# Gating of the GCN message and normalisation of the last block's tiles redistributed between the scalar and vector engines

A Trainium2 kernel in raw Bass, reviewed for correctness before it was run.

## The reference

~~~python
import numpy as np
import jax
import jax.numpy as jnp
def _softmax(x, axis=-1):
    return jax.nn.softmax(x, axis=axis)
def _gelu(x):
    return jax.nn.gelu(x, approximate=True)
def _silu(x):
    return jax.nn.silu(x)
def _sigmoid(x):
    return jax.nn.sigmoid(x)
def _layernorm(x, axis=-1, eps=1e-05):
    m = jnp.mean(x, axis=axis, keepdims=True)
    v = jnp.var(x, axis=axis, keepdims=True)
    return (x - m) / jnp.sqrt(v + eps)
def _scatter_add(tgt, idx, src, axis=0):
    return tgt.at[idx].add(src)
def _segment_sum(src, seg, n):
    return jax.ops.segment_sum(src, seg, n)
kernel_name = 'mk_adj_resnorm_d1_adj_r2_368dfd'
def setup_inputs(seed: int=0):
    np.random.seed(seed)
    _w = jnp.asarray
    def _rec_inputs():
        import jax
        import jax.numpy as jnp
        _gk = jax.random.key(seed)
        x = -0.0005963 + 1.001 * jax.random.normal(jax.random.fold_in(_gk, 1), (2048, 256), jnp.float32)
        _a = jax.random.bernoulli(jax.random.fold_in(_gk, 2), 0.0078125, (2048, 2048))
        _a = jnp.logical_or(_a, jnp.swapaxes(_a, -1, -2))
        _a = jnp.logical_or(_a, jnp.eye(2048, dtype=bool))
        _af = _a.astype(jnp.float32)
        adj = _af
        return (x, adj)
    x, adj = _rec_inputs()
    def _L0_gnn_setup():
        import jax, jax.numpy as jnp
        import numpy as np
        N = 3072
        D_IN = 256
        D_OUT = 256
        DENSITY = 0.005
        key = jax.random.key(seed)
        ks = jax.random.split(key, 12)
        x = jax.random.normal(ks[0], (N, D_IN), dtype=jnp.float32)
        adj_a = (jax.random.uniform(ks[1], (N, N)) < DENSITY).astype(jnp.float32)
        adj_b = (jax.random.uniform(ks[2], (N, N)) < DENSITY).astype(jnp.float32)
        W_sa = jax.random.normal(ks[3], (D_IN, D_OUT), dtype=jnp.float32) * (1.414 / np.sqrt(D_IN + D_OUT))
        a_sa = jax.random.normal(ks[4], (1, 2 * D_OUT), dtype=jnp.float32) * (1.414 / np.sqrt(1 + 2 * D_OUT))
        stdv = 1.0 / np.sqrt(D_OUT)
        W_gcnb = jax.random.uniform(ks[5], (D_IN, D_OUT), minval=-stdv, maxval=stdv, dtype=jnp.float32)
        b_gcnb = jax.random.uniform(ks[6], (D_OUT,), minval=-stdv, maxval=stdv, dtype=jnp.float32)
        s = 1.0 / np.sqrt(2 * D_IN)
        Wa = jax.random.uniform(ks[7], (1, 2 * D_IN), minval=-s, maxval=s, dtype=jnp.float32)
        ba = jax.random.uniform(ks[8], (1,), minval=-s, maxval=s, dtype=jnp.float32)
        Wb = jax.random.uniform(ks[9], (1, 2 * D_IN), minval=-s, maxval=s, dtype=jnp.float32)
        bb = jax.random.uniform(ks[10], (1,), minval=-s, maxval=s, dtype=jnp.float32)
        return {'x': x, 'adj_a': adj_a, 'adj_b': adj_b, 'W_sa': W_sa, 'a_sa': a_sa, 'W_gcnb': W_gcnb, 'b_gcnb': b_gcnb, 'Wa': Wa, 'ba': ba, 'Wb': Wb, 'bb': bb}
    _L0_gnn_all = _L0_gnn_setup()
    _L0_gnn_in = {k: v for k, v in _L0_gnn_all.items() if k in ('W_sa', 'a_sa', 'W_gcnb', 'b_gcnb', 'Wa', 'ba', 'Wb', 'bb')}
    del _L0_gnn_all
    return {'x': x, 'adj': adj, 'L0_gnn_W_sa': _L0_gnn_in['W_sa'], 'L0_gnn_a_sa': _L0_gnn_in['a_sa'], 'L0_gnn_W_gcnb': _L0_gnn_in['W_gcnb'], 'L0_gnn_b_gcnb': _L0_gnn_in['b_gcnb'], 'L0_gnn_Wa': _L0_gnn_in['Wa'], 'L0_gnn_ba': _L0_gnn_in['ba'], 'L0_gnn_Wb': _L0_gnn_in['Wb'], 'L0_gnn_bb': _L0_gnn_in['bb']}
def reference(x, adj, L0_gnn_W_sa, L0_gnn_a_sa, L0_gnn_W_gcnb, L0_gnn_b_gcnb, L0_gnn_Wa, L0_gnn_ba, L0_gnn_Wb, L0_gnn_bb):
    import jax
    import jax.numpy as jnp
    def _L0_gnn_ref(x, adj_a, adj_b, W_sa, a_sa, W_gcnb, b_gcnb, Wa, ba, Wb, bb):
        import jax, jax.numpy as jnp
        import numpy as np
        N = 3072
        D_IN = 256
        D_OUT = 256
        DENSITY = 0.005
        type_sum_a = adj_a @ x
        type_sum_b = adj_b @ x
        attn_a = jax.nn.sigmoid(jnp.concatenate([type_sum_a, x], axis=1) @ Wa.T + ba)
        attn_b = jax.nn.sigmoid(jnp.concatenate([type_sum_b, x], axis=1) @ Wb.T + bb)
        h = x @ W_sa
        Hd = h.shape[1]
        s_left = h @ a_sa[0, :Hd]
        s_right = h @ a_sa[0, Hd:]
        scores = s_left[:, None] + s_right[None, :]
        e = jnp.where(adj_a != 0, jnp.exp(-jax.nn.leaky_relu(scores, 0.01)), 0.0)
        attn = e / (jnp.sum(e, axis=1, keepdims=True) + 1e-05)
        x_a = attn @ h
        x_b = adj_b @ (x @ W_gcnb) + b_gcnb
        return jax.nn.sigmoid(attn_a * x_a + attn_b * x_b)
    x = _layernorm(x + _L0_gnn_ref(x, adj, adj, L0_gnn_W_sa, L0_gnn_a_sa, L0_gnn_W_gcnb, L0_gnn_b_gcnb, L0_gnn_Wa, L0_gnn_ba, L0_gnn_Wb, L0_gnn_bb), axis=-1)
    return x
_drawn_inputs = setup_inputs
def setup_inputs(seed=0):
    import zlib
    import numpy as np
    out = dict(_drawn_inputs(seed))
    spreads = {}
    factors = {'L0_gnn_a_sa': 5.401, 'L0_gnn_b_gcnb': 8.0, 'L0_gnn_Wa': 4.394}
    for name, (base, spread) in spreads.items():
        noise = np.random.default_rng([zlib.crc32(name.encode()), seed]).standard_normal(out[name].shape)
        drawn = base * np.exp(spread * noise) if base else spread * noise
        out[name] = jnp.asarray(drawn.astype(out[name].dtype))
    for name, factor in factors.items():
        out[name] = (out[name] * factor).astype(out[name].dtype)
    return out
~~~

## The kernel before

This version passed the check below.

~~~python
from contextlib import ExitStack
import math
import concourse.bass as bass
from concourse import mybir
F32 = mybir.dt.float32
F16 = mybir.dt.float16
BF16 = mybir.dt.bfloat16
ALU = mybir.AluOpType
ACT = mybir.ActivationFunctionType
AX = mybir.AxisListType
MAXABS = bass.bass_isa.ReduceOp.absmax
MAX = bass.bass_isa.ReduceOp.max
P = 128
N = 2048
D = 256
KT = D // P
JT = N // P
IB = 512
NB = N // IB
IT = IB // P
GJ = 4
NG = JT // GJ
RC = 2 * D + 4
HC = D + 1
G0 = D + 2
GC = D + 2
ST = 8
SF = 8
LEAK = 0.01
EPS_SUM = 1e-5
EPS_VAR = 1e-5
S6_AFTER = 3
RELU_AT = (5, 8)
EXP_AT = (7, 10)
CAST_AT = (8, 11)
LOW_AT = (10, 13)
PRE = len(RELU_AT)
TAIL = 7
FSHIFT = 14 * math.log(2.0)
XTOP = 2.0 ** 14
RDOWN = 2.0 ** -21
BIG = 1e30
TINY = 1e-30
UNSCALE = 1.0 / (XTOP * XTOP * RDOWN)
def graph_layer(nc, xT, xrows, adjT, w_rhs, w_small, w_saT, a_cols, b_row, gate_bias, expo, out):
    with ExitStack() as ctx:
        def sb(name, shape, dt):
            return ctx.enter_context(nc.sbuf_tensor(name, shape, dt))
        def psum(name):
            return ctx.enter_context(nc.psum_tensor(name, [P, 512], F32))
        def sem(name):
            return ctx.enter_context(nc.semaphore(name))
        x_t = sb("x_t", [P, KT, N], F32)
        x_parts = sb("x_parts", [P, 2, KT * N], F16)
        x_hi, x_lo = x_parts[:, 0, :], x_parts[:, 1, :]
        w_f = sb("w_f", [P, KT, 2 * D], F32)
        w_hi = sb("w_hi", [P, KT, 2 * D], F16)
        w_lo = sb("w_lo", [P, KT, 2 * D], F16)
        w6 = sb("w6", [P, KT, 6], F32)
        wsat = sb("wsat", [P, KT, D], F32)
        acols = sb("acols", [P, KT, 2], F32)
        ones = sb("ones", [P, P], F32)
        vl_wide = sb("vl_wide", [P, KT, P], F32)
        peaks_x = sb("peaks_x", [P, NB], F32)
        peak_x = sb("peak_x", [P, 1], F32)
        peaks_w = sb("peaks_w", [P, 2], F32)
        peak_w = sb("peak_w", [P, 2], F32)
        top_x = sb("top_x", [P, 1], F32)
        top_w = sb("top_w", [P, 2], F32)
        inv_x = sb("inv_x", [P, 1], F32)
        inv_w = sb("inv_w", [P, 2], F32)
        scale_x = sb("scale_x", [P, 1], F32)
        scale_w = sb("scale_w", [P, 2], F32)
        w6_hi = sb("w6_hi", [P, KT, 6], F16)
        w6_lo = sb("w6_lo", [P, KT, 6], F16)
        unscale6 = sb("unscale6", [P, 1], F32)
        unscale = sb("unscale", [P, 1], F32)
        rscale = sb("rscale", [P, 1], F32)
        s6 = sb("s6", [P, JT, 6], F32)
        nsr = sb("nsr", [P, JT], F32)
        nsr_top = sb("nsr_top", [P, 1], F32)
        shift = sb("shift", [P, 1], F32)
        expo_f = sb("expo_f", [P, JT], F32)
        expo_q = sb("expo_q", [P, 1], F32)
        q = sb("q", [P, JT], F32)
        q_un = sb("q_un", [P, JT], F32)
        zc = sb("zc", [P, JT, 2], F32)
        zbias = sb("zbias", [P, 2], F32)
        bg = sb("bg", [P, D], F32)
        halfpow = sb("halfpow", [P, IT], F32)
        u_f = sb("u_f", [P, JT, 2], F32)
        sl_wide = sb("sl_wide", [P, N], F32)
        adj = sb("adj", [P, NB * JT * IB], F16)
        miss = sb("miss", [P, 2, GJ * IB], BF16)
        f_32 = sb("f_32", [P, SF, IB], F32)
        f_hi = sb("f_hi", [P, ST, IB], F16)
        f_lo = sb("f_lo", [P, ST, IB], F16)
        r_hi = sb("r_hi", [P, JT, RC], F16)
        r_lo = sb("r_lo", [P, JT, RC], F16)
        x_r = sb("x_r", [P, JT, D], F32)
        mix_a, mix_b, mix_c, th = (x_t[:, k, h * IT * D:(h + 1) * IT * D].rearrange("p (t d) -> p t d", t=IT)
                                   for k in range(KT) for h in range(2))
        late = x_parts[:].rearrange("p a b -> p (a b)").bitcast(F32)
        res = late[:, 0:IT * D].rearrange("p (t d) -> p t d", t=IT)
        att_s = late[:, IT * D:IT * (D + GC)].rearrange("p (t d) -> p t d", t=IT)
        gcn_s = late[:, IT * (D + GC):IT * (D + 2 * GC)].rearrange("p (t d) -> p t d", t=IT)
        z = sb("z", [P, IT, 2], F32)
        th_z = sb("th_z", [P, IT, 2], F32)
        gate = sb("gate", [P, IT, 2], F32)
        den = sb("den", [P, IT], F32)
        rden = sb("rden", [P, IT], F32)
        alpha = sb("alpha", [P, IT], F32)
        alpha2 = sb("alpha2", [P, IT], F32)
        beta = sb("beta", [P, IT], F32)
        stats = sb("stats", [P, IT, 6], F32)
        mean2 = sb("mean2", [P, IT], F32)
        spread = sb("spread", [P, IT], F32)
        diff = sb("diff", [P, IT], F32)
        diff2 = sb("diff2", [P, IT], F32)
        mean = sb("mean", [P, IT], F32)
        var_in = sb("var_in", [P, IT], F32)
        mv = sb("mv", [P, IT, 2], F32)
        var_eps = sb("var_eps", [P, IT], F32)
        rstd = sb("rstd", [P, IT], F32)
        nmr = sb("nmr", [P, IT], F32)
        att = [psum(f"att{i}") for i in range(IT)]
        gcn = [psum(f"gcn{i}") for i in range(IT)]
        v_loaded = sem("v_loaded")
        w_loaded = sem("w_loaded")
        misc_loaded = sem("misc_loaded")
        x_loaded = [sem(f"x_loaded{c}") for c in range(NB)]
        peak_parts = sem("peak_parts")
        rows_loaded = sem("rows_loaded")
        adj_dma = [sem(f"adj_dma{i}") for i in range(4)]
        adj_ready = sem("adj_ready")
        ones_set = sem("ones_set")
        v_done = sem("v_done")
        v_copied = sem("v_copied")
        vl_set = sem("vl_set")
        s6_done = sem("s6_done")
        s6_copied = sem("s6_copied")
        sl_done = sem("sl_done")
        sl_copied = sem("sl_copied")
        peak_w_done = sem("peak_w_done")
        peak_x_done = sem("peak_x_done")
        top_w_done = sem("top_w_done")
        top_x_done = sem("top_x_done")
        dve_step = sem("dve_step")
        scale_w_set = sem("scale_w_set")
        scale_x_set = sem("scale_x_set")
        w6_split = sem("w6_split")
        nsr_top_done = sem("nsr_top_done")
        shift_done = sem("shift_done")
        expo_set = sem("expo_set")
        q_done = sem("q_done")
        wh_done = sem("wh_done")
        w_split = sem("w_split")
        xh_done = sem("xh_done")
        xl_done = sem("xl_done")
        r_done = sem("r_done")
        rh_done = sem("rh_done")
        rl_done = sem("rl_done")
        r_cols = sem("r_cols")
        miss_set = sem("miss_set")
        relu_done = sem("relu_done")
        f32_done = sem("f32_done")
        fh_done = sem("fh_done")
        fl_done = sem("fl_done")
        gcn_sums = sem("gcn_sums")
        sums_done = sem("sums_done")
        unit_used = sem("unit_used")
        att_out = sem("att_out")
        gcn_out = sem("gcn_out")
        z_set = sem("z_set")
        thz_done = sem("thz_done")
        gate_set = sem("gate_set")
        mixa_done = sem("mixa_done")
        mixc_done = sem("mixc_done")
        th_done = sem("th_done")
        var_set = sem("var_set")
        rstd_done = sem("rstd_done")
        norm_set = sem("norm_set")
        half_added = sem("half_added")
        mixb_done = sem("mixb_done")
        res_done = sem("res_done")
        stats_done = sem("stats_done")
        res_out = sem("res_out")
        stored = sem("stored")
        block = ctx.enter_context(nc.Block())
        x_hi3 = x_hi.rearrange("p (k i) -> p k i", k=KT)
        x_lo3 = x_lo.rearrange("p (k i) -> p k i", k=KT)
        r_banks = [*att, *gcn[2:]]
        def r_bank(t):
            return r_banks[t % len(r_banks)][:].rearrange("p (h d) -> p h d", h=2)
        def halves(r, t):
            return r[:, t, 0:2 * G0].rearrange("p (h d) -> p h d", h=2)[:, :, 0:D]
        def wait_sums(eng, b, it):
            if it == IT - 1 and not (isinstance(b, int) and b == NB - 1):
                eng.wait_ge(unit_used, b * JT + JT)
            else:
                eng.wait_ge(sums_done, b * (IT - 1) + it + 1)
        @block.sync
        def _(sp):
            sp.dma_start(wsat[:], w_saT).then_inc(v_loaded, 16)
            sp.dma_start(acols[:], a_cols).then_inc(v_loaded, 16)
            sp.dma_start(w6[:, :, 0:4], w_small).then_inc(v_loaded, 16)
            for c in range(NB):
                sp.dma_start(x_t[:, :, c * IB:(c + 1) * IB], xT[:, :, c * IB:(c + 1) * IB]).then_inc(x_loaded[c], 16)
            sp.dma_start(w_f[:], w_rhs).then_inc(w_loaded, 16)
            sp.dma_start(zbias[:], gate_bias.partition_broadcast(P)).then_inc(misc_loaded, 16)
            sp.dma_start(bg[:], b_row.partition_broadcast(P)).then_inc(misc_loaded, 16)
            sp.dma_start(halfpow[:], expo.partition_broadcast(P)).then_inc(misc_loaded, 16)
            sp.wait_ge(adj_ready, NG)
            sp.dma_start(x_r[:], xrows).then_inc(rows_loaded, 16)
            with sp.Fori(0, NB - 1) as b:
                sp.wait_ge(res_out, b * IT + IT)
                sp.dma_start(out[:, bass.ds(b * IT, IT), :],
                             x_r[:, bass.ds(b * IT, IT), :]).then_inc(stored, 16)
            for m in range(JT - IT, JT):
                sp.wait_ge(res_out, m + 1)
                sp.dma_start(out[:, m, :], x_r[:, m, :]).then_inc(stored, 16)
            sp.wait_ge(stored, (NB - 1 + IT) * 16)
        @block.gpsimd
        def _(pool):
            def load_adj(n):
                pool.dma_start(adj[:, n * GJ * IB:(n + 1) * GJ * IB],
                               adjT[:, n * GJ * IB:(n + 1) * GJ * IB]).then_inc(adj_dma[n % 4], 16)
            def landed(n):
                pool.wait_ge(adj_dma[n % 4], 16 * (n // 4 + 1))
                pool.sem_inc(adj_ready, 1)
            pool.wait_ge(peak_x_done, 1)
            nc.gpsimd.partition_all_reduce(top_x[:], peak_x[:], P, MAXABS).then_inc(top_x_done, 1)
            pool.wait_ge(peak_w_done, 1)
            nc.gpsimd.partition_all_reduce(top_w[:], peak_w[:], P, MAXABS).then_inc(top_w_done, 1)
            load_adj(0)
            load_adj(1)
            landed(0)
            pool.wait_ge(nsr_top_done, 1)
            nc.gpsimd.partition_all_reduce(shift[:], nsr_top[:], P, MAX).then_inc(shift_done, 1)
            load_adj(2)
            load_adj(3)
            for n in range(4, NB * NG):
                load_adj(n)
                landed(n - 3)
            for n in range(NB * NG - 3, NB * NG):
                landed(n)
            pool.wait_ge(misc_loaded, 16 * 3)
            with pool.Fori(0, NB - 1) as b:
                pool.wait_ge(var_set, b + 1)
                nc.gpsimd.tensor_tensor(rstd[:], var_eps[:], halfpow[:], ALU.pow).then_inc(rstd_done, 1)
            for it in range(IT):
                pool.wait_ge(var_set, NB + it)
                nc.gpsimd.tensor_tensor(rstd[:, it:it + 1], var_eps[:, it:it + 1], halfpow[:, it:it + 1],
                                        ALU.pow).then_inc(rstd_done, 1)
        @block.scalar
        def _(act):
            def exp_f(p, h, jt):
                act.wait_ge(relu_done, 2 * p + h + 1)
                nc.scalar.activation(f_32[:, jt % SF, :], f_32[:, jt % SF, :], ACT.Exp,
                                     bias=expo_f[:, jt:jt + 1], scale=-(1.0 - LEAK)).then_inc(f32_done, 1)
            def cast_f(p, jt):
                act.wait_ge(f32_done, 2 * p + 2)
                if not isinstance(p, int) or 2 * p >= ST:
                    act.wait_ge(unit_used, 2 * p - ST + 2)
                nc.scalar.copy(f_hi[:, jt % ST:jt % ST + 2, :], f_32[:, jt % SF:jt % SF + 2, :])\
                  .then_inc(fh_done, 1)
            def pair(p, jt):
                exp_f(p, 0, jt)
                exp_f(p, 1, jt + 1)
                if not isinstance(p, int) or p > PRE:
                    cast_f(p - 1, (jt - 2) % JT)
            def sl_copy(c):
                act.wait_ge(sl_done, c + 1)
                nc.scalar.copy(sl_wide[:, c * IB:(c + 1) * IB], att[c][:]).then_inc(sl_copied, 1)
            def x_high(c):
                nc.scalar.activation(x_hi3[:, :, c * IB:(c + 1) * IB], x_t[:, :, c * IB:(c + 1) * IB], ACT.Copy,
                                     scale=scale_x[:]).then_inc(xh_done, 1)
            act.wait_ge(v_done, 1)
            nc.scalar.copy(w6[:, :, 4:6], gcn[0][:, 0:2 * KT].rearrange("p (k c) -> p k c", k=KT))\
              .then_inc(v_copied, 1)
            sl_copy(0)
            act.wait_ge(scale_x_set, 1)
            x_high(0)
            act.wait_ge(scale_w_set, 1)
            for k in range(KT):
                nc.scalar.activation(w_hi[:, k, :], w_f[:, k, :], ACT.Copy,
                                     scale=scale_w[:, 0:1]).then_inc(wh_done, 1)
            x_high(1)
            sl_copy(1)
            x_high(2)
            sl_copy(2)
            x_high(3)
            sl_copy(3)
            for t in range(JT):
                act.wait_ge(r_done, t + 1)
                nc.scalar.activation(halves(r_hi, t), r_bank(t), ACT.Copy, scale=RDOWN).then_inc(rh_done, 1)
                if t == S6_AFTER + 2:
                    act.wait_ge(expo_set, 1)
                    nc.scalar.activation(q[:], s6[:, :, 4], ACT.Exp, bias=expo_q[:], scale=-LEAK).then_inc(q_done, 1)
                if t in EXP_AT:
                    exp_f(EXP_AT.index(t), 0, 2 * EXP_AT.index(t))
                    exp_f(EXP_AT.index(t), 1, 2 * EXP_AT.index(t) + 1)
                if t in CAST_AT:
                    cast_f(CAST_AT.index(t), 2 * CAST_AT.index(t))
            for p in range(PRE, JT // 2):
                pair(p, 2 * p)
                if p < IT + PRE:
                    g = p - PRE
                    act.wait_ge(rows_loaded, 16)
                    nc.scalar.activation(x_r[:, g * IT:(g + 1) * IT, :], x_r[:, g * IT:(g + 1) * IT, :],
                                         ACT.Copy, bias=0.5).then_inc(half_added, 1)
            def sums_copy(b):
                for it in range(IT):
                    wait_sums(act, b, it)
                    nc.scalar.copy(gcn_s[:, it, :], gcn[it][:, 0:GC]).then_inc(gcn_out, 1)
                    nc.scalar.copy(att_s[:, it, 0:HC], att[it][:, 0:HC]).then_inc(att_out, 1)
            def normalise(b):
                act.wait_ge(norm_set, b + 1)
                for it in range(IT):
                    nc.scalar.activation(x_r[:, bass.ds(b * IT + it, 1), :], res[:, it, :], ACT.Identity,
                                         scale=rstd[:, it:it + 1], bias=nmr[:, it:it + 1]).then_inc(res_out, 1)
            def tanh_gates(b):
                act.wait_ge(z_set, b + 1)
                nc.scalar.activation(th_z[:], z[:], ACT.Tanh, scale=0.5).then_inc(thz_done, 1)
            def gated_bias(it, gates):
                act.wait_ge(gate_set, gates)
                nc.scalar.activation(mix_a[:, it, :], bg[:], ACT.Copy,
                                     scale=gate[:, it, 1:2]).then_inc(mixa_done, 1)
            def tanh_mix(b, it):
                act.wait_ge(mixc_done, b * IT + it + 1)
                nc.scalar.activation(th[:, it, :], mix_c[:, it, :], ACT.Tanh, scale=0.5).then_inc(th_done, 1)
            act.wait_ge(misc_loaded, 16 * 3)
            def block_steps(b):
                for h in range(JT // 2):
                    pair(b * (JT // 2) + h, 2 * h)
                    if h == 2:
                        sums_copy(b - 1)
                    if h == 3:
                        tanh_gates(b - 1)
                    if h == 4:
                        for it in range(IT):
                            gated_bias(it, b)
                    if h == 5:
                        for it in range(IT):
                            tanh_mix(b - 1, it)
            with act.Fori(1, NB - 1) as b:
                block_steps(b)
                normalise(b - 1)
            block_steps(NB - 1)
            cast_f(NB * JT // 2 - 1, JT - 2)
            normalise(NB - 2)
            def gate_tanh(it):
                act.wait_ge(z_set, NB + it)
                nc.scalar.activation(th_z[:, it, :], z[:, it, :], ACT.Tanh, scale=0.5).then_inc(thz_done, 1)
            gate_tanh(0)
            gate_tanh(1)
            gated_bias(0, NB)
            for it in range(IT):
                if it + 1 < IT:
                    gated_bias(it + 1, NB + it + 1)
                tanh_mix(NB - 1, it)
                if it + 2 < IT:
                    gate_tanh(it + 2)
        @block.vector
        def _(dve):
            chain = [0]
            def link(ins):
                chain[0] += 1
                ins.then_inc(dve_step, 1)
                dve.wait_ge(dve_step, chain[0])
            def missing(b, g):
                dve.wait_ge(adj_ready, b * NG + g + 1)
                nc.vector.tensor_scalar(miss[:, g % 2, :], adj[:, bass.ds((b * NG + g) * GJ * IB, GJ * IB)],
                                        0.0, BIG, ALU.is_equal, ALU.mult).then_inc(miss_set, 1)
            def masked_relu(n, b, jt):
                dve.wait_ge(miss_set, b * NG + jt // GJ + 1)
                nc.vector.scalar_tensor_tensor(
                    out=f_32[:, jt % SF, :], in0=sl_wide[:, bass.ds(b * IB, IB)], scalar=s6[:, jt, 5:6],
                    in1=miss[:, (jt // GJ) % 2, (jt % GJ) * IB:(jt % GJ + 1) * IB],
                    op0=ALU.add, op1=ALU.max).then_inc(relu_done, 1)
            def low_part(p, jt):
                dve.wait_ge(fh_done, p + 1)
                if not isinstance(p, int) or 2 * p >= ST:
                    dve.wait_ge(unit_used, 2 * p - ST + 2)
                nc.vector.tensor_tensor(f_lo[:, jt % ST:jt % ST + 2, :], f_32[:, jt % SF:jt % SF + 2, :],
                                        f_hi[:, jt % ST:jt % ST + 2, :], ALU.subtract).then_inc(fl_done, 1)
            def relus(p, b, jt):
                if jt % GJ == 0:
                    missing(b, jt // GJ)
                masked_relu(2 * p, b, jt)
                masked_relu(2 * p + 1, b, jt + 1)
            def pair(p, b, jt):
                relus(p, b, jt)
                if not isinstance(p, int) or p >= PRE + 2:
                    low_part(p - 2, (jt - 4) % JT)
            def x_low(c):
                dve.wait_ge(xh_done, c + 1)
                nc.vector.scalar_tensor_tensor(
                    out=x_lo3[:, :, c * IB:(c + 1) * IB], in0=x_t[:, :, c * IB:(c + 1) * IB],
                    scalar=scale_x[:], in1=x_hi3[:, :, c * IB:(c + 1) * IB],
                    op0=ALU.mult, op1=ALU.subtract).then_inc(xl_done, 1)
            nc.vector.memset(ones[:], 1.0).then_inc(ones_set, 1)
            nc.vector.memset(r_hi[:, :, D:D + 2], 1.0).then_inc(r_cols, 1)
            dve.wait_ge(ones_set, 1)
            def peak_of_x(c):
                dve.wait_ge(x_loaded[c], 16)
                nc.vector.tensor_reduce(peaks_x[:, c:c + 1], x_t[:, :, c * IB:(c + 1) * IB], AX.XY, ALU.max,
                                        apply_absolute_value=True).then_inc(peak_parts, 1)
            dve.wait_ge(v_copied, 1)
            for k in range(KT):
                nc.vector.tensor_scalar(vl_wide[:, k, :], ones[:], w6[:, k, 4:5], None,
                                        ALU.mult).then_inc(vl_set, 1)
            nc.vector.tensor_reduce(peaks_w[:, 1:2], w6[:], AX.XY, ALU.max, apply_absolute_value=True)
            for c in range(NB):
                peak_of_x(c)
            dve.wait_ge(peak_parts, NB)
            link(nc.vector.tensor_reduce(peaks_x[:, 0:1], peaks_x[:], AX.X, ALU.max))
            nc.vector.tensor_scalar(peak_x[:], peaks_x[:, 0:1], TINY, None, ALU.max).then_inc(peak_x_done, 1)
            dve.wait_ge(w_loaded, 16)
            link(nc.vector.tensor_reduce(peaks_w[:, 0:1], w_f[:], AX.XY, ALU.max, apply_absolute_value=True))
            nc.vector.tensor_tensor(peak_w[:, 0:1], peaks_w[:, 0:1], peaks_w[:, 1:2], ALU.max)
            nc.vector.tensor_scalar(peak_w[:, 1:2], peaks_w[:, 1:2], TINY, None, ALU.max).then_inc(peak_w_done, 1)
            dve.wait_ge(top_x_done, 1)
            link(nc.vector.reciprocal(inv_x[:], top_x[:]))
            nc.vector.tensor_scalar(scale_x[:], inv_x[:], XTOP, None, ALU.mult).then_inc(scale_x_set, 1)
            dve.wait_ge(top_w_done, 1)
            link(nc.vector.tensor_scalar(top_w[:, 0:1], top_w[:, 0:1], TINY, None, ALU.max))
            link(nc.vector.reciprocal(inv_w[:], top_w[:]))
            nc.vector.tensor_scalar(scale_w[:], inv_w[:], XTOP, None, ALU.mult).then_inc(scale_w_set, 1)
            dve.wait_ge(scale_x_set, 1)
            x_low(0)
            for k in range(KT):
                dve.wait_ge(wh_done, k + 1)
                nc.vector.scalar_tensor_tensor(out=w_lo[:, k, :], in0=w_f[:, k, :], scalar=scale_w[:, 0:1],
                                               in1=w_hi[:, k, :], op0=ALU.mult,
                                               op1=ALU.subtract).then_inc(w_split, 1)
            x_low(1)
            dve.wait_ge(scale_w_set, 1)
            link(nc.vector.tensor_scalar(w6_hi[:], w6[:], scale_w[:, 1:2], None, ALU.mult))
            nc.vector.scalar_tensor_tensor(out=w6_lo[:], in0=w6[:], scalar=scale_w[:, 1:2], in1=w6_hi[:],
                                           op0=ALU.mult, op1=ALU.subtract).then_inc(w6_split, 1)
            nc.vector.tensor_scalar(unscale[:], top_x[:], top_w[:, 0:1], UNSCALE, ALU.mult, ALU.mult)
            nc.vector.tensor_scalar(unscale6[:], top_x[:], top_w[:, 1:2], 1.0 / (XTOP * XTOP), ALU.mult, ALU.mult)
            link(nc.vector.tensor_scalar(rscale[:], scale_x[:], scale_w[:, 0:1], RDOWN, ALU.mult, ALU.mult))
            x_low(2)
            x_low(3)
            def small_columns():
                dve.wait_ge(s6_done, 1)
                nc.vector.tensor_scalar(s6[:], gcn[1][:, 0:JT * 6].rearrange("p (t c) -> p t c", t=JT),
                                        unscale6[:], None, ALU.mult).then_inc(s6_copied, 1)
                dve.wait_ge(s6_copied, 1)
                link(nc.vector.tensor_scalar(nsr[:], s6[:, :, 5], -LEAK, None, ALU.mult))
                nc.vector.tensor_reduce(nsr_top[:], nsr[:], AX.X, ALU.max).then_inc(nsr_top_done, 1)
                link(nc.vector.tensor_scalar(u_f[:], s6[:, :, 0:2], rscale[:], None, ALU.mult))
                link(nc.vector.tensor_copy(r_hi[:, :, G0 + D:G0 + D + 2], u_f[:]))
                nc.vector.tensor_tensor(r_lo[:, :, G0 + D:G0 + D + 2], u_f[:], r_hi[:, :, G0 + D:G0 + D + 2],
                                        ALU.subtract).then_inc(r_cols, 1)
                dve.wait_ge(misc_loaded, 16 * 3)
                for c in range(2):
                    nc.vector.tensor_scalar(zc[:, :, c], s6[:, :, 2 + c], zbias[:, c:c + 1], None, ALU.add)
            def exponents():
                dve.wait_ge(shift_done, 1)
                nc.vector.tensor_scalar(expo_q[:], shift[:], -FSHIFT, None, ALU.add)
                nc.vector.tensor_scalar(expo_f[:], nsr[:], shift[:], FSHIFT, ALU.subtract, ALU.add)\
                  .then_inc(expo_set, 1)
            dve.wait_ge(sl_copied, 1)
            for t in range(JT):
                dve.wait_ge(rh_done, t + 1)
                nc.vector.scalar_tensor_tensor(
                    out=halves(r_lo, t), in0=r_bank(t), scalar=RDOWN,
                    in1=halves(r_hi, t), op0=ALU.mult, op1=ALU.subtract).then_inc(rl_done, 1)
                if t == S6_AFTER:
                    small_columns()
                if t == S6_AFTER + 1:
                    exponents()
                if t in RELU_AT:
                    relus(RELU_AT.index(t), 0, 2 * RELU_AT.index(t))
                if t in LOW_AT:
                    low_part(LOW_AT.index(t), 2 * LOW_AT.index(t))
            dve.wait_ge(q_done, 1)
            nc.vector.tensor_scalar(q_un[:], q[:], unscale[:], None, ALU.mult)
            for p in range(PRE, JT // 2):
                pair(p, 0, 2 * p)
            base = chain[0]
            LINKS = 7
            def block_link(b, k, ins):
                ins.then_inc(dve_step, 1)
                dve.wait_ge(dve_step, base + b * LINKS + k + 1)
            def gates_in(b):
                dve.wait_ge(gcn_out, (b + 1) * IT + IT)
                nc.vector.scalar_tensor_tensor(out=z[:], in0=gcn_s[:, :, D:D + 2], scalar=unscale[:],
                                               in1=zc[:, bass.ds(b * IT, IT), :], op0=ALU.mult,
                                               op1=ALU.add).then_inc(z_set, 1)
                dve.wait_ge(att_out, (b + 1) * IT + IT)
                block_link(b, 0, nc.vector.tensor_tensor(den[:], att_s[:, :, D], q[:, bass.ds(b * IT, IT)],
                                                         ALU.mult))
                block_link(b, 1, nc.vector.tensor_scalar(den[:], den[:], EPS_SUM, None, ALU.add))
                block_link(b, 2, nc.vector.reciprocal(rden[:], den[:]))
                block_link(b, 3, nc.vector.tensor_tensor(alpha[:], rden[:], q_un[:, bass.ds(b * IT, IT)],
                                                         ALU.mult))
            def gates_out(b):
                dve.wait_ge(thz_done, b + 1)
                nc.vector.tensor_scalar(gate[:], th_z[:], 0.5, 0.5, ALU.mult, ALU.add).then_inc(gate_set, 1)
                dve.wait_ge(gate_set, b + 1)
                nc.vector.tensor_scalar(beta[:], gate[:, :, 1], unscale[:], None, ALU.mult)
                block_link(b, 4, nc.vector.tensor_tensor(alpha2[:], alpha[:], gate[:, :, 0], ALU.mult))
            def mix_gcn(b, it, gcn_in):
                dve.wait_ge(mixa_done, b * IT + it + 1)
                nc.vector.scalar_tensor_tensor(out=mix_b[:, it, :], in0=gcn_in, scalar=beta[:, it:it + 1],
                                               in1=mix_a[:, it, :], op0=ALU.mult,
                                               op1=ALU.add).then_inc(mixb_done, 1)
            def mix_att(b, it, att_in):
                dve.wait_ge(mixb_done, b * IT + it + 1)
                nc.vector.scalar_tensor_tensor(out=mix_c[:, it, :], in0=att_in, scalar=alpha2[:, it:it + 1],
                                               in1=mix_b[:, it, :], op0=ALU.mult,
                                               op1=ALU.add).then_inc(mixc_done, 1)
            def residual(b, it):
                dve.wait_ge(th_done, b * IT + it + 1)
                nc.vector.scalar_tensor_tensor(out=res[:, it, :], in0=th[:, it, :], scalar=0.5,
                                               in1=x_r[:, bass.ds(b * IT + it, 1), :], op0=ALU.mult,
                                               op1=ALU.add).then_inc(res_done, 1)
                dve.wait_ge(res_done, b * IT + it + 1)
                nc.vector.bn_stats(stats[:, it, :], res[:, it, :]).then_inc(stats_done, 1)
            def variance(b):
                dve.wait_ge(stats_done, b * IT + IT)
                nc.vector.tensor_tensor(mean2[:], stats[:, :, 1], stats[:, :, 4], ALU.add)
                nc.vector.tensor_tensor(spread[:], stats[:, :, 2], stats[:, :, 5], ALU.add)
                block_link(b, 5, nc.vector.tensor_tensor(diff[:], stats[:, :, 1], stats[:, :, 4], ALU.subtract))
                nc.vector.tensor_scalar(mean[:], mean2[:], 0.5, None, ALU.mult)
                nc.vector.tensor_scalar(var_in[:], spread[:], 1.0 / D, EPS_VAR, ALU.mult, ALU.add)
                block_link(b, 6, nc.vector.tensor_tensor(diff2[:], diff[:], diff[:], ALU.mult))
                nc.vector.scalar_tensor_tensor(out=var_eps[:], in0=diff2[:], scalar=0.25, in1=var_in[:],
                                               op0=ALU.mult, op1=ALU.add).then_inc(var_set, 1)
            def norm_bias(b):
                dve.wait_ge(rstd_done, b + 1)
                nc.vector.scalar_tensor_tensor(out=nmr[:], in0=mean[:], scalar=-1.0, in1=rstd[:], op0=ALU.mult,
                                               op1=ALU.mult).then_inc(norm_set, 1)
            dve.wait_ge(half_added, IT)
            dve.wait_ge(sl_copied, NB)
            def block_steps(b):
                for h in range(JT // 2):
                    pair(b * (JT // 2) + h, b, 2 * h)
                    if h == 3:
                        gates_in(b - 1)
                    if h == 4:
                        gates_out(b - 1)
                    if h == 5:
                        for it in range(IT):
                            mix_gcn(b - 1, it, gcn_s[:, it, 0:D])
                            mix_att(b - 1, it, att_s[:, it, 0:D])
                    if h == 6:
                        for it in range(IT):
                            residual(b - 1, it)
                        variance(b - 1)
            with dve.Fori(1, NB - 1) as b:
                block_steps(b)
                norm_bias(b - 1)
            block_steps(NB - 1)
            norm_bias(NB - 2)
            low_part(NB * JT // 2 - 2, JT - 4)
            low_part(NB * JT // 2 - 1, JT - 2)
            chain[0] = base + (NB - 1) * LINKS
            def mark(ins):
                chain[0] += 1
                ins.then_inc(dve_step, 1)
                return chain[0]
            def gate_input(it):
                dve.wait_ge(gcn_sums, it + 1)
                nc.vector.scalar_tensor_tensor(out=z[:, it, :], in0=gcn[it][:, D:D + 2], scalar=unscale[:],
                                               in1=zc[:, (NB - 1) * IT + it, :], op0=ALU.mult,
                                               op1=ALU.add).then_inc(z_set, 1)
            def gates_of(it):
                dve.wait_ge(thz_done, NB + it)
                nc.vector.tensor_scalar(gate[:, it, :], th_z[:, it, :], 0.5, 0.5, ALU.mult,
                                        ALU.add).then_inc(gate_set, 1)
            def beta_of(it):
                dve.wait_ge(gate_set, NB + it)
                return mark(nc.vector.tensor_scalar(beta[:, it:it + 1], gate[:, it, 1:2], unscale[:], None,
                                                    ALU.mult))
            def tile_steps(it):
                m, one = (NB - 1) * IT + it, slice(it, it + 1)
                wait_sums(dve, NB - 1, it)
                den_set = mark(nc.vector.tensor_scalar(den[:, one], att[it][:, D:D + 1], q[:, m:m + 1], EPS_SUM,
                                                       ALU.mult, ALU.add))
                if it + 1 < IT:
                    gates_of(it + 1)
                dve.wait_ge(dve_step, den_set)
                rden_set = mark(nc.vector.reciprocal(rden[:, one], den[:, one]))
                if it + 1 < IT:
                    beta_set = beta_of(it + 1)
                dve.wait_ge(dve_step, rden_set)
                alpha_set = mark(nc.vector.tensor_scalar(alpha2[:, one], rden[:, one], q_un[:, m:m + 1],
                                                         gate[:, it, 0:1], ALU.mult, ALU.mult))
                dve.wait_ge(dve_step, alpha_set)
                mix_att(NB - 1, it, att[it][:, 0:D])
                if it >= 1:
                    normalise(it - 1)
                if it + 1 < IT:
                    dve.wait_ge(dve_step, beta_set)
                    mix_gcn(NB - 1, it + 1, gcn[it + 1][:, 0:D])
                if it + 2 < IT:
                    gate_input(it + 2)
                residual(NB - 1, it)
                dve.wait_ge(stats_done, m + 1)
                mv_set = mark(nc.vector.bn_aggr(mv[:, it, :], stats[:, it, :]))
                dve.wait_ge(dve_step, mv_set)
                nc.vector.tensor_scalar(var_eps[:, one], mv[:, it, 1:2], EPS_VAR, None,
                                        ALU.add).then_inc(var_set, 1)
            def normalise(it):
                m, one = (NB - 1) * IT + it, slice(it, it + 1)
                dve.wait_ge(rstd_done, NB + it)
                nc.vector.tensor_scalar(x_r[:, m, :], res[:, it, :], mv[:, it, 0:1], rstd[:, one], ALU.subtract,
                                        ALU.mult).then_inc(res_out, 1)
            gate_input(0)
            gate_input(1)
            gates_of(0)
            dve.wait_ge(dve_step, beta_of(0))
            mix_gcn(NB - 1, 0, gcn[0][:, 0:D])
            for it in range(IT):
                tile_steps(it)
            normalise(IT - 1)
        @block.tensor
        def _(pe):
            pe.wait_ge(v_loaded, 16 * 3)
            for k in range(KT):
                for dk in range(KT):
                    ins = nc.tensor.matmul(gcn[0][:, 2 * k:2 * k + 2], wsat[:, dk, k * P:(k + 1) * P],
                                           acols[:, dk, :], start=(dk == 0), stop=(dk == KT - 1))
            ins.then_inc(v_done, 1)
            pe.wait_ge(vl_set, KT)
            for c in range(NB):
                pe.wait_ge(x_loaded[c], 16)
                for k in range(KT):
                    ins = nc.tensor.matmul(att[c][:], vl_wide[:, k, :], x_t[:, k, c * IB:(c + 1) * IB],
                                           start=(k == 0), stop=(k == KT - 1))
                ins.then_inc(sl_done, 1)
            def x_products(out_ap, t, w_high, w_lowp):
                for k in range(KT):
                    xs = slice(k * N + t * P, k * N + (t + 1) * P)
                    for i, (xx, ww) in enumerate(((x_hi, w_high), (x_hi, w_lowp), (x_lo, w_high))):
                        ins = nc.tensor.matmul(out_ap, xx[:, xs], ww[:, k, :],
                                               start=(k == 0 and i == 0), stop=(k == KT - 1 and i == 2))
                return ins
            pe.wait_ge(w_split, KT)
            for t in range(JT):
                if t >= len(r_banks):
                    pe.wait_ge(rl_done, t - len(r_banks) + 1)
                elif t < NB:
                    pe.wait_ge(sl_copied, t + 1)
                pe.wait_ge(xl_done, t // IT + 1)
                x_products(r_banks[t % len(r_banks)][:], t, w_hi, w_lo).then_inc(r_done, 1)
                if t == S6_AFTER:
                    pe.wait_ge(w6_split, 1)
                    pe.wait_ge(xl_done, NB)
                    for m in range(JT):
                        ins = x_products(gcn[1][:, 6 * m:6 * m + 6], m, w6_hi, w6_lo)
                    ins.then_inc(s6_done, 1)
            pe.wait_ge(r_cols, 2)
            pe.wait_ge(s6_copied, 1)
            pe.sem_inc(gcn_out, IT)
            pe.sem_inc(att_out, IT)
            last = NB - 1
            def adj_part(b, jt, it):
                a = adj[:, bass.ds((b * JT + jt) * IB + it * P, P)]
                if jt == 0:
                    pe.wait_ge(gcn_out, b * IT + it + 1)
                nc.tensor.matmul(gcn[it][:, 0:GC], a, r_hi[:, jt, G0:RC], start=(jt == 0), stop=False,
                                 skip_group_check=True)
                return nc.tensor.matmul(gcn[it][:, 0:GC], a, r_lo[:, jt, G0:RC], start=False,
                                        stop=(jt == JT - 1), skip_group_check=True)
            def high_part(b, jt, it):
                f = f_hi[:, jt % ST, it * P:(it + 1) * P]
                if jt == 0:
                    pe.wait_ge(rl_done, JT - IT + it + 1)
                    pe.wait_ge(att_out, b * IT + it + 1)
                nc.tensor.matmul(att[it][:, 0:HC], f, r_hi[:, jt, 0:HC], start=(jt == 0), stop=False,
                                 skip_group_check=True)
                nc.tensor.matmul(att[it][:, 0:D], f, r_lo[:, jt, 0:D], start=False, stop=False,
                                 skip_group_check=True)
            def low_part(b, jt, it):
                ins = nc.tensor.matmul(att[it][:, 0:HC], f_lo[:, jt % ST, it * P:(it + 1) * P],
                                       r_hi[:, jt, 0:HC], start=False, stop=(jt == JT - 1),
                                       skip_group_check=True)
                if jt == JT - 1 and (it < IT - 1 or b is last):
                    ins.then_inc(sums_done, 1)
                return ins
            def unit(b, jt):
                pe.wait_ge(rl_done, max(jt + 1, JT - IT))
                if jt % GJ == 0:
                    pe.wait_ge(adj_ready, b * NG + jt // GJ + 1)
                if jt in (0, JT - 1):
                    for it in range(IT):
                        adj_part(b, jt, it)
                        if it == 0:
                            pe.wait_ge(fh_done, b * (JT // 2) + jt // 2 + 1)
                            pe.wait_ge(fl_done, b * (JT // 2) + jt // 2 + 1)
                        high_part(b, jt, it)
                        ins = low_part(b, jt, it)
                else:
                    for it in range(IT):
                        adj_part(b, jt, it)
                    pe.wait_ge(fh_done, b * (JT // 2) + jt // 2 + 1)
                    for it in range(IT):
                        high_part(b, jt, it)
                    pe.wait_ge(fl_done, b * (JT // 2) + jt // 2 + 1)
                    for it in range(IT):
                        ins = low_part(b, jt, it)
                return ins
            with pe.Fori(0, NB - 1) as b:
                for jt in range(JT):
                    unit(b, jt).then_inc(unit_used, 1)
            for jt in range(JT - TAIL):
                unit(last, jt).then_inc(unit_used, 1)
            pe.wait_ge(adj_ready, NB * NG)
            def tail_adj(it):
                for jt in range(JT - TAIL, JT):
                    ins = adj_part(last, jt, it)
                ins.then_inc(gcn_sums, 1)
            tail_adj(0)
            for it in range(IT):
                if it + 1 < IT:
                    tail_adj(it + 1)
                for jt in range(JT - TAIL, JT):
                    if it == 0:
                        pe.wait_ge(fh_done, (last * JT + jt) // 2 + 1)
                    high_part(last, jt, it)
                    if it == 0:
                        pe.wait_ge(fl_done, (last * JT + jt) // 2 + 1)
                    low_part(last, jt, it)
def kernel(x, adj, L0_gnn_W_sa, L0_gnn_a_sa, L0_gnn_W_gcnb, L0_gnn_b_gcnb, L0_gnn_Wa, L0_gnn_ba, L0_gnn_Wb,
           L0_gnn_bb):
    import numpy as np
    import concourse.bacc as bacc
    from concourse.bass_utils import run_bass_kernel_spmd
    x, adj = np.asarray(x), np.asarray(adj)
    w_sa, w_g = np.asarray(L0_gnn_W_sa), np.asarray(L0_gnn_W_gcnb)
    a_sa, wa, wb = np.asarray(L0_gnn_a_sa)[0], np.asarray(L0_gnn_Wa)[0], np.asarray(L0_gnn_Wb)[0]
    def rows(m):
        return np.ascontiguousarray(m.reshape(-1, P, m.shape[-1]).transpose(1, 0, 2))
    arrays = {
        "in_xT": rows(np.ascontiguousarray(x.T)),
        "in_xrows": rows(x),
        "in_adjT": np.ascontiguousarray(
            adj.T.reshape(JT, P, NB, IB).transpose(1, 2, 0, 3).reshape(P, NB * JT * IB)),
        "in_w": rows(np.concatenate([w_sa, w_g], axis=1)),
        "in_w_small": rows(np.stack([wa[:D], wb[:D], wa[D:], wb[D:]], axis=1)),
        "in_w_saT": rows(np.ascontiguousarray(w_sa.T)),
        "in_a_cols": rows(np.stack([a_sa[:D], a_sa[D:]], axis=1)),
        "in_b_row": np.ascontiguousarray(np.asarray(L0_gnn_b_gcnb)),
        "in_gate_bias": np.concatenate([np.asarray(L0_gnn_ba), np.asarray(L0_gnn_bb)]),
        "in_exponent": np.full((IT,), -0.5, np.float32),
    }
    nc = bacc.Bacc("TRN2", target_bir_lowering=False, num_devices=1)
    args = [nc.dram_tensor(name, a.shape, mybir.dt.from_np(a.dtype), kind="ExternalInput").ap()
            for name, a in arrays.items()]
    out = nc.dram_tensor("out_dram", (P, JT, D), F32, kind="ExternalOutput").ap()
    graph_layer(nc, *args, out)
    r = run_bass_kernel_spmd(nc, [arrays], core_ids=[0])
    got = r.results[0]["out_dram"]
    return np.ascontiguousarray(got.transpose(1, 0, 2).reshape(N, D))
~~~

## The change

The GCN branch now forms its ungated message `gcn * unscale + bg` on the vector engine as soon as the sums exist, and the scalar engine multiplies it by the gate into `mix_b`. This removes `beta` and shortens the path that follows the gate. In the last block, the vector engine computes only `nmr` for the first three tiles, and the scalar engine applies the normalisation through `tile_normalise`. The final tile keeps the direct vector-engine `normalise`, since nothing follows it.

~~~diff
--- before.py
+++ after.py
@@ -110,9 +110,8 @@
         den = sb("den", [P, IT], F32)
         rden = sb("rden", [P, IT], F32)
         alpha = sb("alpha", [P, IT], F32)
         alpha2 = sb("alpha2", [P, IT], F32)
-        beta = sb("beta", [P, IT], F32)
         stats = sb("stats", [P, IT, 6], F32)
         mean2 = sb("mean2", [P, IT], F32)
         spread = sb("spread", [P, IT], F32)
         diff = sb("diff", [P, IT], F32)
@@ -321,12 +320,13 @@
                                          scale=rstd[:, it:it + 1], bias=nmr[:, it:it + 1]).then_inc(res_out, 1)
             def tanh_gates(b):
                 act.wait_ge(z_set, b + 1)
                 nc.scalar.activation(th_z[:], z[:], ACT.Tanh, scale=0.5).then_inc(thz_done, 1)
-            def gated_bias(it, gates):
+            def gated_gcn(b, it, gates):
+                act.wait_ge(mixa_done, b * IT + it + 1)
                 act.wait_ge(gate_set, gates)
-                nc.scalar.activation(mix_a[:, it, :], bg[:], ACT.Copy,
-                                     scale=gate[:, it, 1:2]).then_inc(mixa_done, 1)
+                nc.scalar.activation(mix_b[:, it, :], mix_a[:, it, :], ACT.Copy,
+                                     scale=gate[:, it, 1:2]).then_inc(mixb_done, 1)
             def tanh_mix(b, it):
                 act.wait_ge(mixc_done, b * IT + it + 1)
                 nc.scalar.activation(th[:, it, :], mix_c[:, it, :], ACT.Tanh, scale=0.5).then_inc(th_done, 1)
             act.wait_ge(misc_loaded, 16 * 3)
@@ -338,9 +338,9 @@
                     if h == 3:
                         tanh_gates(b - 1)
                     if h == 4:
                         for it in range(IT):
-                            gated_bias(it, b)
+                            gated_gcn(b - 1, it, b)
                     if h == 5:
                         for it in range(IT):
                             tanh_mix(b - 1, it)
             with act.Fori(1, NB - 1) as b:
@@ -351,17 +351,23 @@
             normalise(NB - 2)
             def gate_tanh(it):
                 act.wait_ge(z_set, NB + it)
                 nc.scalar.activation(th_z[:, it, :], z[:, it, :], ACT.Tanh, scale=0.5).then_inc(thz_done, 1)
+            def tile_normalise(it):
+                act.wait_ge(norm_set, NB + it)
+                nc.scalar.activation(x_r[:, (NB - 1) * IT + it, :], res[:, it, :], ACT.Identity,
+                                     scale=rstd[:, it:it + 1], bias=nmr[:, it:it + 1]).then_inc(res_out, 1)
             gate_tanh(0)
             gate_tanh(1)
-            gated_bias(0, NB)
+            gated_gcn(NB - 1, 0, NB)
             for it in range(IT):
                 if it + 1 < IT:
-                    gated_bias(it + 1, NB + it + 1)
+                    gated_gcn(NB - 1, it + 1, NB + it + 1)
                 tanh_mix(NB - 1, it)
                 if it + 2 < IT:
                     gate_tanh(it + 2)
+                if it >= 1:
+                    tile_normalise(it - 1)
         @block.vector
         def _(dve):
             chain = [0]
             def link(ins):
@@ -501,15 +507,12 @@
             def gates_out(b):
                 dve.wait_ge(thz_done, b + 1)
                 nc.vector.tensor_scalar(gate[:], th_z[:], 0.5, 0.5, ALU.mult, ALU.add).then_inc(gate_set, 1)
                 dve.wait_ge(gate_set, b + 1)
-                nc.vector.tensor_scalar(beta[:], gate[:, :, 1], unscale[:], None, ALU.mult)
                 block_link(b, 4, nc.vector.tensor_tensor(alpha2[:], alpha[:], gate[:, :, 0], ALU.mult))
-            def mix_gcn(b, it, gcn_in):
-                dve.wait_ge(mixa_done, b * IT + it + 1)
-                nc.vector.scalar_tensor_tensor(out=mix_b[:, it, :], in0=gcn_in, scalar=beta[:, it:it + 1],
-                                               in1=mix_a[:, it, :], op0=ALU.mult,
-                                               op1=ALU.add).then_inc(mixb_done, 1)
+            def gcn_message(it, gcn_in):
+                nc.vector.scalar_tensor_tensor(out=mix_a[:, it, :], in0=gcn_in, scalar=unscale[:], in1=bg[:],
+                                               op0=ALU.mult, op1=ALU.add).then_inc(mixa_done, 1)
             def mix_att(b, it, att_in):
                 dve.wait_ge(mixb_done, b * IT + it + 1)
                 nc.vector.scalar_tensor_tensor(out=mix_c[:, it, :], in0=att_in, scalar=alpha2[:, it:it + 1],
                                                in1=mix_b[:, it, :], op0=ALU.mult,
@@ -541,13 +544,14 @@
                 for h in range(JT // 2):
                     pair(b * (JT // 2) + h, b, 2 * h)
                     if h == 3:
                         gates_in(b - 1)
+                        for it in range(IT):
+                            gcn_message(it, gcn_s[:, it, 0:D])
                     if h == 4:
                         gates_out(b - 1)
                     if h == 5:
                         for it in range(IT):
-                            mix_gcn(b - 1, it, gcn_s[:, it, 0:D])
                             mix_att(b - 1, it, att_s[:, it, 0:D])
                     if h == 6:
                         for it in range(IT):
                             residual(b - 1, it)
@@ -568,16 +572,15 @@
                 dve.wait_ge(gcn_sums, it + 1)
                 nc.vector.scalar_tensor_tensor(out=z[:, it, :], in0=gcn[it][:, D:D + 2], scalar=unscale[:],
                                                in1=zc[:, (NB - 1) * IT + it, :], op0=ALU.mult,
                                                op1=ALU.add).then_inc(z_set, 1)
+            def gcn_of(it):
+                gate_input(it)
+                gcn_message(it, gcn[it][:, 0:D])
             def gates_of(it):
                 dve.wait_ge(thz_done, NB + it)
                 nc.vector.tensor_scalar(gate[:, it, :], th_z[:, it, :], 0.5, 0.5, ALU.mult,
                                         ALU.add).then_inc(gate_set, 1)
-            def beta_of(it):
-                dve.wait_ge(gate_set, NB + it)
-                return mark(nc.vector.tensor_scalar(beta[:, it:it + 1], gate[:, it, 1:2], unscale[:], None,
-                                                    ALU.mult))
             def tile_steps(it):
                 m, one = (NB - 1) * IT + it, slice(it, it + 1)
                 wait_sums(dve, NB - 1, it)
                 den_set = mark(nc.vector.tensor_scalar(den[:, one], att[it][:, D:D + 1], q[:, m:m + 1], EPS_SUM,
@@ -585,38 +588,37 @@
                 if it + 1 < IT:
                     gates_of(it + 1)
                 dve.wait_ge(dve_step, den_set)
                 rden_set = mark(nc.vector.reciprocal(rden[:, one], den[:, one]))
-                if it + 1 < IT:
-                    beta_set = beta_of(it + 1)
                 dve.wait_ge(dve_step, rden_set)
                 alpha_set = mark(nc.vector.tensor_scalar(alpha2[:, one], rden[:, one], q_un[:, m:m + 1],
                                                          gate[:, it, 0:1], ALU.mult, ALU.mult))
                 dve.wait_ge(dve_step, alpha_set)
                 mix_att(NB - 1, it, att[it][:, 0:D])
                 if it >= 1:
-                    normalise(it - 1)
-                if it + 1 < IT:
-                    dve.wait_ge(dve_step, beta_set)
-                    mix_gcn(NB - 1, it + 1, gcn[it + 1][:, 0:D])
+                    tile_norm_bias(it - 1)
                 if it + 2 < IT:
-                    gate_input(it + 2)
+                    gcn_of(it + 2)
                 residual(NB - 1, it)
                 dve.wait_ge(stats_done, m + 1)
                 mv_set = mark(nc.vector.bn_aggr(mv[:, it, :], stats[:, it, :]))
                 dve.wait_ge(dve_step, mv_set)
                 nc.vector.tensor_scalar(var_eps[:, one], mv[:, it, 1:2], EPS_VAR, None,
                                         ALU.add).then_inc(var_set, 1)
+            def tile_norm_bias(it):
+                one = slice(it, it + 1)
+                dve.wait_ge(rstd_done, NB + it)
+                nc.vector.scalar_tensor_tensor(out=nmr[:, one], in0=mv[:, it, 0:1], scalar=-1.0,
+                                               in1=rstd[:, one], op0=ALU.mult, op1=ALU.mult)\
+                  .then_inc(norm_set, 1)
             def normalise(it):
                 m, one = (NB - 1) * IT + it, slice(it, it + 1)
                 dve.wait_ge(rstd_done, NB + it)
                 nc.vector.tensor_scalar(x_r[:, m, :], res[:, it, :], mv[:, it, 0:1], rstd[:, one], ALU.subtract,
                                         ALU.mult).then_inc(res_out, 1)
-            gate_input(0)
-            gate_input(1)
+            gcn_of(0)
+            gcn_of(1)
             gates_of(0)
-            dve.wait_ge(dve_step, beta_of(0))
-            mix_gcn(NB - 1, 0, gcn[0][:, 0:D])
             for it in range(IT):
                 tile_steps(it)
             normalise(IT - 1)
         @block.tensor
~~~

## The check

The check is the build for the chip, then a run in the instruction-level simulator with its race detector on. The run must end, and the outputs must be finite and agree with the reference within bounds. The ways it can end:

A. it passes
B. a data race: two accesses to the same memory (SBUF, PSUM or DRAM) that nothing orders, a PSUM bank conflict among them
C. a semaphore race: a wait that different increments can meet, or an increment or clear that is not ordered with a wait and can change what the wait sees
D. deadlock or hang: instructions wait on each other for ever, whether the build finds the cycle, the simulator stops, or the run times out
E. NaN or inf turns up in an output or on the way
F. wrong values: finite, but they differ from the reference by more than the check allows
G. a read of memory that was never written or still holds another tile's data, or an access out of bounds
H. the build refuses the kernel: no space, an operand or instruction that the hardware rules do not allow, or a check of the builder such as low-precision accumulation
I. the chip stops the program with an error

## The review, before the run

The riskiest area is the last block's tail, where output rows now come from two engines but are announced on one counter.

**`res_out` and the final stores.** Here NB = 4, IT = 4, JT = 16.
- Blocks 0 to 2 give 12 increments, all from the scalar engine.
- The tail adds three from the scalar engine (`tile_normalise(0..2)`) and one from the vector engine (`normalise(IT - 1)`).
- The sync engine runs `sp.wait_ge(res_out, m + 1)` for m = 12..15 and stores row m each time, so it takes the increments to arrive in tile order.

Order of the scalar engine's end: `tanh_mix(3, 2)`, `tile_normalise(1)`, `tanh_mix(3, 3)`, `tile_normalise(2)`.

Order of the vector engine's end: `mix_att(3, 3)`, `tile_norm_bias(2)`, `residual(3, 3)` (waits `th_done` 16), `bn_stats`, `bn_aggr`, `var_eps`, the `rstd_done` 7 wait, `normalise(3)`.

- The last scalar-engine event the vector engine observes is `th_done` 16, from `tanh_mix(3, 3)`. That puts `tile_normalise(0)` and `(1)` before `normalise(3)`, so waits 13 and 14 are sound.
- `tile_normalise(2)` is issued after that event. Neither `norm_set` nor `rstd_done` makes the vector engine or Pool wait for it.
- The wait for 15 can therefore be met by scalar increments 13 and 14 plus the vector engine's, with `x_r[:, 14, :]` still unwritten.
- Wait 16 needs all four increments and is sound.

Timing favours the scalar engine, so the values would probably be right, but no wait enforces it. Before the change, all four tail increments came from the vector engine in program order.

**`mix_a`.** The vector engine writes it at h == 3. The scalar engine reads it after `act.wait_ge(mixa_done, b * IT + it + 1)`. The next overwrite follows `mix_att`, which waited on `mixb_done`, so the reads have finished. The bytes alias `x_t`; before the first write the vector engine has passed `xh_done` 4 and `dve.wait_ge(sl_copied, NB)`, which cover the scalar and PE reads. Safe.

**`mix_b`.** It is now written by the scalar engine. The earlier vector read is covered by `mixc_done` in `tanh_mix`. The `x_t` alias is covered by `sl_done`, and by `r_done`, which follows PE's `xl_done` waits. Safe.

**`gcn_s`.** Its reads move to h == 3, after the `gcn_out` wait in `gates_in`. The next `sums_copy` comes after the scalar engine saw `mixa_done`. Safe.

**`gate` after `beta_of` is removed.** The explicit vector wait on `gate_set` in the tail is gone, and `alpha2` reads `gate[:, it, 0:1]`. For tile 0 the `den` step was issued after `gates_of(0)` and is waited on. For later tiles the previous tile's `rden` step was issued after `gates_of(it)` and is waited on. In-order completion covers the read; `var_in` and `mean2` already rely on the same idiom in the passing version. Overwrites of `gate` follow `mixb_done`. Safe.

**`nmr` and `rstd` in the tail.** The scalar engine's `normalise(NB - 2)` precedes `gate_tanh(0)`, and `gates_of(0)` waits `thz_done` 4. So `tile_norm_bias` and Pool's later writes cannot overtake those reads. `norm_set` is 3 before the tail and then 4, 5, 6, matching the waits. Safe.

**Counts and liveness.** `mixa_done` and `mixb_done` each reach 16. `gate_set`, `z_set` and `thz_done` each reach 7, matching `NB + it`. In the loop the chain runs z, tanh, gate, `gated_gcn`, `mix_att`, `tanh_mix`, each step issued no later than its consumer. Walking all four tail tiles finds no cycle. `LINKS` is still 7, since the removed in-loop `beta` was not linked.

**PSUM.** `gcn_message(it, gcn[it][:, 0:D])` follows `gcn_sums` ≥ it + 1, after PE's last write to that bank. The scalar engine does not touch it then. Safe.

**Numerics and operands.** `gate * (unscale * gcn + bg)` equals the old form, and `Identity` with scale `rstd` and bias `-mean * rstd` is the same normalisation. `bg` is covered by `misc_loaded` 48 on the vector engine.

The place deserving least trust is the store of row 14 behind `res_out` 15.

Chances: A 12%, B 10%, C 72%, D 2%, E 0.5%, F 1.5%, G 0.5%, H 1%, I 0.5%.

Forecast: C.

## The result

The version failed with a semaphore race.

~~~text
SemaphoreRace: DVE (I-1324) increments semaphore 165:res_out from 15 to 16 and is not ordered after SP (I-89)'s wait for it >= 15, which can be met by Activation (I-648) (incremented it to 15) and also by this update: on hardware the wait may pass after either.
~~~

## The repair

A later version passed the same check. Against the failing version:

~~~diff
--- before.py
+++ after.py
@@ -184,6 +184,7 @@
         res_done = sem("res_done")
         stats_done = sem("stats_done")
         res_out = sem("res_out")
+        last_out = sem("last_out")
         stored = sem("stored")
         block = ctx.enter_context(nc.Block())
         x_hi3 = x_hi.rearrange("p (k i) -> p k i", k=KT)
@@ -216,7 +217,10 @@
                 sp.dma_start(out[:, bass.ds(b * IT, IT), :],
                              x_r[:, bass.ds(b * IT, IT), :]).then_inc(stored, 16)
             for m in range(JT - IT, JT):
-                sp.wait_ge(res_out, m + 1)
+                if m < JT - 1:
+                    sp.wait_ge(res_out, m + 1)
+                else:
+                    sp.wait_ge(last_out, 1)
                 sp.dma_start(out[:, m, :], x_r[:, m, :]).then_inc(stored, 16)
             sp.wait_ge(stored, (NB - 1 + IT) * 16)
         @block.gpsimd
@@ -610,17 +614,17 @@
                 nc.vector.scalar_tensor_tensor(out=nmr[:, one], in0=mv[:, it, 0:1], scalar=-1.0,
                                                in1=rstd[:, one], op0=ALU.mult, op1=ALU.mult)\
                   .then_inc(norm_set, 1)
-            def normalise(it):
-                m, one = (NB - 1) * IT + it, slice(it, it + 1)
+            def normalise_last():
+                it = IT - 1
                 dve.wait_ge(rstd_done, NB + it)
-                nc.vector.tensor_scalar(x_r[:, m, :], res[:, it, :], mv[:, it, 0:1], rstd[:, one], ALU.subtract,
-                                        ALU.mult).then_inc(res_out, 1)
+                nc.vector.tensor_scalar(x_r[:, JT - 1, :], res[:, it, :], mv[:, it, 0:1], rstd[:, it:it + 1],
+                                        ALU.subtract, ALU.mult).then_inc(last_out, 1)
             gcn_of(0)
             gcn_of(1)
             gates_of(0)
             for it in range(IT):
                 tile_steps(it)
-            normalise(IT - 1)
+            normalise_last()
         @block.tensor
         def _(pe):
             pe.wait_ge(v_loaded, 16 * 3)
~~~

## Which parts matter

Each of these was run through the same check:

- only the part of the repair at lines 187 to 187 (from `stored = sem("stored")`) of the failing version: failed with a semaphore race, as before
- the repair without its part at lines 219 to 219 (from `sp.wait_ge(res_out, m + 1)`) of the failing version: deadlocked ("DeadlockException: Deadlock detected! / simulate(): machine quiescent with 5 timeline(s) still parked — deadlock: /   core 0 I-2792: parked on SemWait { wait: SyncWait { sync_type: semaphore, id: 97, ant_name: Some("barrier_Pool_Activation_PE_DVE_SP_release"), wait_mode: sem_ge_imm, wait_value: Some(1), wait_reg: None }, receive_overhead_ns: 4 }")

## Why

The fault is one counter, `res_out`, raised by two engines whose last increments are unordered. With NB = 4, IT = 4 and JT = 16, the scalar engine raises it 12 times for the first three blocks. `normalise(b - 1)` in the loop gives 8 and `normalise(NB - 2)` gives 4. In the tail, `tile_normalise(0)`, `(1)` and `(2)` take it to 13, 14 and 15. The vector engine adds one through `normalise(IT - 1)`, its only increment of this semaphore.

The sync engine reads the count as a tile number. `sp.wait_ge(res_out, m + 1)` waits for 15 at m = 14, then stores `x_r[:, 14, :]`, the tile that `tile_normalise(2)` writes. That reading holds only if the first 15 increments are the scalar engine's.

On the scalar side the code order is `tanh_mix(NB - 1, it)` for the last tile, then `tile_normalise(2)`. The vector engine's `normalise(IT - 1)` waits for `rstd_done`. That chain goes back through `var_set` and the last `residual` to `th_done` 16, which `tanh_mix` for the last tile raises. `tile_normalise(2)` comes after that event. No later scalar event reaches the vector engine before it increments, so the order is free.

The message matches this count:
- The increment to 15 by Activation is `tile_normalise(2)`.
- The DVE increment from 15 to 16 is `normalise(IT - 1)`.
- The SP wait for 15 is the one at m = 14.

In the simulated run the scalar increment came first. The detector objects because two increments from 14, in either order, can meet the wait. Before the change, all four tail increments came from the vector engine in program order.

The waits for 13 and 14 are not exposed in this way, because `tile_normalise(1)` precedes the last `tanh_mix` in scalar order. The message says nothing about them.

The repair gives the vector engine its own semaphore. `normalise_last` raises `last_out`, and the sync engine waits for `last_out` 1 before the last store. `res_out` now has 15 increments, all from the scalar engine in its program order, so its wait for 15 needs `tile_normalise(2)` itself. This is a cure, since each store now waits on the engine that wrote its row.

The runs of parts agree:
- The declaration of `last_out` alone left the semaphore race as before.
- The repair without the sync engine's part deadlocked. By the count, the sync engine still waits for `res_out` 16 at m = 15, in code order before `sp.wait_ge(stored, (NB - 1 + IT) * 16)`. The increment that would supply the sixteenth has gone to `last_out`, so the wait can never be met. The printed line shows only one of the five parked timelines, at a barrier; that the sync engine is the cause is read from the code.
- The declaration and the sync part without the vector engine's change were not run. By the count nothing would raise `last_out`.

Renaming `normalise` to `normalise_last`, and writing `JT - 1` for `(NB - 1) * IT + it`, have nothing to do with the cure, since both give row 15. The redistribution of the GCN message and its gate is untouched by the repair and passes with it.

The evidence does not settle whether the vector engine's increment could come first in practice. Before it, the vector engine must still do the residual, the statistics and the wait for Pool, while the scalar engine has one activation left.

## On a chip

It could do harm: if the vector engine's increment arrived before `tile_normalise(2)` finished, the sync engine could store `x_r[:, 14, :]` while some or all of it still held `x + 0.5`, so 128 output rows could be wrong without any error. This rests on the code, on the message's "on hardware the wait may pass after either", and on the Trainium skill's "Trainium Architecture — The Big Picture", which says that engines run in parallel and synchronise only through semaphores. The window is narrow by the code order, and no chip run is shown.

## The review in hindsight

The review was right, in both the letter and the place. The deciding step was to list the ends of the scalar and vector programs side by side and find the last scalar event that the vector engine observes: "The last scalar-engine event the vector engine observes is `th_done` 16, from `tanh_mix(3, 3)`." From there it followed that `tile_normalise(2)` has no ordering against `normalise(3)`. It then named the exact wait: "The wait for 15 can therefore be met by scalar increments 13 and 14 plus the vector engine's".

It also separated the safe waits for 13, 14 and 16 from the exposed one, and did not let "Timing favours the scalar engine" turn the forecast into a pass. Apart from the wait for 16, which the repair replaced with the wait on `last_out`, the parts it closed as safe were left unchanged by the repair, and the repaired version passed.

## What to carry to other kernels

When a change moves some of the producers of a counted semaphore to another engine, list every increment with its engine and check each intermediate wait value against them. A wait for n is sound only if no other set of increments can reach n first, so each later increment from another engine must be ordered after that wait or after the increments it is meant to count. Where the two engines have no such order, give each its own semaphore and change the producer and the waiter together: here the half repair deadlocked. The likely timing is no defence, since the run was refused although the intended increment arrived first.
